# Starting values of the three cross-batch handshake semaphores (input load, final result, output store) and their seeding before the batch loop

A Trainium2 kernel in raw Bass, reviewed for correctness before it was run.

## The reference

~~~python
import numpy as np
import jax
import jax.numpy as jnp
def _softmax(x, axis=-1):
    return jax.nn.softmax(x, axis=axis)
def _gelu(x):
    return jax.nn.gelu(x, approximate=True)
def _silu(x):
    return jax.nn.silu(x)
def _sigmoid(x):
    return jax.nn.sigmoid(x)
def _layernorm(x, axis=-1, eps=1e-05):
    m = jnp.mean(x, axis=axis, keepdims=True)
    v = jnp.var(x, axis=axis, keepdims=True)
    return (x - m) / jnp.sqrt(v + eps)
def _scatter_add(tgt, idx, src, axis=0):
    return tgt.at[idx].add(src)
def _segment_sum(src, seg, n):
    return jax.ops.segment_sum(src, seg, n)
kernel_name = 'mk_sandwich_d2_jaxref_r8_5611af'
def setup_inputs(seed: int=0):
    np.random.seed(seed)
    _w = jnp.asarray
    def _L0_attn_setup():
        import jax, jax.numpy as jnp
        import numpy as np
        B, S, E, H, P = (2, 256, 128, 16, 256)
        HD = E // H
        key = jax.random.key(seed)
        ks = jax.random.split(key, 10)
        std = E ** (-0.5)
        x = jax.random.normal(ks[0], (B, S, E), jnp.float32)
        Wq = jax.random.normal(ks[1], (E, E), jnp.float32) * std
        Wk = jax.random.normal(ks[2], (E, E), jnp.float32) * std
        Wv = jax.random.normal(ks[3], (E, E), jnp.float32) * std
        Wo = jax.random.normal(ks[4], (E, E), jnp.float32) * std
        rel_key = jax.random.normal(ks[5], (P, HD), jnp.float32) * 0.02
        z = jnp.zeros((E,), jnp.float32)
        return {'x': x, 'Wq': Wq, 'bq': z, 'Wk': Wk, 'bk': z, 'Wv': Wv, 'bv': z, 'Wo': Wo, 'bo': z, 'rel_key': rel_key}
    _L0_attn_in = _L0_attn_setup()
    def _L0_ffn_setup():
        import jax, jax.numpy as jnp
        import numpy as np
        DIM = 128
        HIDDEN = 384
        SCALE = 1.0 / 127.0
        def _dequant(w_int, dtype):
            return w_int.astype(dtype) * jnp.asarray(SCALE, dtype)
        key = jax.random.key(seed)
        k_x, k_g, k_u, k_d = jax.random.split(key, 4)
        x = jax.random.normal(k_x, (4, 256, DIM), dtype=jnp.float32)
        w_gate = jax.random.randint(k_g, (HIDDEN, DIM), -127, 128, dtype=jnp.int32)
        w_up = jax.random.randint(k_u, (HIDDEN, DIM), -127, 128, dtype=jnp.int32)
        w_down = jax.random.randint(k_d, (DIM, HIDDEN), -127, 128, dtype=jnp.int32)
        return {'x': x, 'w_gate': w_gate, 'w_up': w_up, 'w_down': w_down}
    _L0_ffn_in = _L0_ffn_setup()
    def _L1_attn_setup():
        import jax, jax.numpy as jnp
        import numpy as np
        EMBED_DIM = 128
        NUM_HEADS = 16
        def quat_norm(q, eps=1e-06):
            r, i, j, k = jnp.split(q, 4, axis=-1)
            n = jnp.sqrt(r * r + i * i + j * j + k * k + eps)
            return jnp.concatenate([r / n, i / n, j / n, k / n], axis=-1)
        def quat_linear(x, W, b):
            B, T, D = x.shape
            D4 = D // 4
            xs = x.reshape(B, T, 4, D4)
            A = jnp.einsum('btcd,wdo->btcwo', xs, W) + b
            r = A[:, :, 0, 0] - A[:, :, 1, 1] - A[:, :, 2, 2] - A[:, :, 3, 3]
            i = A[:, :, 1, 0] + A[:, :, 0, 1] + A[:, :, 3, 2] - A[:, :, 2, 3]
            j = A[:, :, 2, 0] - A[:, :, 3, 1] + A[:, :, 0, 2] + A[:, :, 1, 3]
            k = A[:, :, 3, 0] + A[:, :, 2, 1] - A[:, :, 1, 2] + A[:, :, 0, 3]
            return jnp.concatenate([r, i, j, k], axis=-1)
        key = jax.random.key(seed)
        ks = jax.random.split(key, 10)
        B, T, D = (2, 256, EMBED_DIM)
        D4 = D // 4
        s = 0.02
        x = jax.random.normal(ks[0], (B, T, D), dtype=jnp.float32)
        def proj(kw, kb):
            W = jax.random.normal(kw, (4, D4, D4), dtype=jnp.float32) * s
            b = jax.random.normal(kb, (4, D4), dtype=jnp.float32) * s
            return (W, b)
        qW, qb = proj(ks[1], ks[2])
        kW, kb = proj(ks[3], ks[4])
        vW, vb = proj(ks[5], ks[6])
        oW, ob = proj(ks[7], ks[8])
        J = jax.random.normal(ks[9], (D,), dtype=jnp.float32) * 0.01
        return {'x': x, 'qW': qW, 'qb': qb, 'kW': kW, 'kb': kb, 'vW': vW, 'vb': vb, 'oW': oW, 'ob': ob, 'J': J}
    _L1_attn_in = _L1_attn_setup()
    def _L1_ffn_setup():
        import jax, jax.numpy as jnp
        import numpy as np
        NUM_EXPERTS = 8
        TOP_K = 2
        key = jax.random.key(seed)
        ks = jax.random.split(key, 6)
        B, S, D, F = (2, 256, 128, 512)
        E = NUM_EXPERTS
        sd = 1.0 / np.sqrt(D)
        sf = 1.0 / np.sqrt(F)
        return {'x': jax.random.normal(ks[0], (B, S, D), dtype=jnp.float32), 'gate_w': jax.random.normal(ks[1], (E, D), dtype=jnp.float32) * sd, 'w1': jax.random.uniform(ks[2], (F, E, D), dtype=jnp.float32, minval=-sd, maxval=sd), 'b1': jax.random.uniform(ks[3], (E, F), dtype=jnp.float32, minval=-sd, maxval=sd), 'w2': jax.random.uniform(ks[4], (D, E, F), dtype=jnp.float32, minval=-sf, maxval=sf), 'b2': jax.random.uniform(ks[5], (E, D), dtype=jnp.float32, minval=-sf, maxval=sf)}
    _L1_ffn_in = _L1_ffn_setup()
    _d = {'L0_attn_x': _L0_attn_in['x'], 'L0_attn_Wq': _L0_attn_in['Wq'], 'L0_attn_bq': _L0_attn_in['bq'], 'L0_attn_Wk': _L0_attn_in['Wk'], 'L0_attn_bk': _L0_attn_in['bk'], 'L0_attn_Wv': _L0_attn_in['Wv'], 'L0_attn_bv': _L0_attn_in['bv'], 'L0_attn_Wo': _L0_attn_in['Wo'], 'L0_attn_bo': _L0_attn_in['bo'], 'L0_attn_rel_key': _L0_attn_in['rel_key'], 'L0_ffn_w_gate': _L0_ffn_in['w_gate'], 'L0_ffn_w_up': _L0_ffn_in['w_up'], 'L0_ffn_w_down': _L0_ffn_in['w_down'], 'L1_attn_qW': _L1_attn_in['qW'], 'L1_attn_qb': _L1_attn_in['qb'], 'L1_attn_kW': _L1_attn_in['kW'], 'L1_attn_kb': _L1_attn_in['kb'], 'L1_attn_vW': _L1_attn_in['vW'], 'L1_attn_vb': _L1_attn_in['vb'], 'L1_attn_oW': _L1_attn_in['oW'], 'L1_attn_ob': _L1_attn_in['ob'], 'L1_attn_J': _L1_attn_in['J'], 'L1_ffn_gate_w': _L1_ffn_in['gate_w'], 'L1_ffn_w1': _L1_ffn_in['w1'], 'L1_ffn_b1': _L1_ffn_in['b1'], 'L1_ffn_w2': _L1_ffn_in['w2'], 'L1_ffn_b2': _L1_ffn_in['b2']}
    _x0 = _d['L0_attn_x']
    _d['L0_attn_x'] = jax.random.normal(jax.random.fold_in(jax.random.key(seed), 1), (4, 512, 128), dtype=_x0.dtype)
    del _x0
    return _d
def reference(L0_attn_x, L0_attn_Wq, L0_attn_bq, L0_attn_Wk, L0_attn_bk, L0_attn_Wv, L0_attn_bv, L0_attn_Wo, L0_attn_bo, L0_attn_rel_key, L0_ffn_w_gate, L0_ffn_w_up, L0_ffn_w_down, L1_attn_qW, L1_attn_qb, L1_attn_kW, L1_attn_kb, L1_attn_vW, L1_attn_vb, L1_attn_oW, L1_attn_ob, L1_attn_J, L1_ffn_gate_w, L1_ffn_w1, L1_ffn_b1, L1_ffn_w2, L1_ffn_b2):
    def _L0_attn_ref(x, Wq, bq, Wk, bk, Wv, bv, Wo, bo, rel_key):
        import jax, jax.numpy as jnp
        import numpy as np
        B, S, E, H, P = (2, 256, 128, 16, 256)
        HD = E // H
        b, s, e = x.shape
        p, hd = rel_key.shape
        h = e // hd
        scale = hd ** (-0.5)
        def split_heads(t):
            return t.reshape(b, s, h, hd).transpose(0, 2, 1, 3)
        q = split_heads(x @ Wq + bq)
        k = split_heads(x @ Wk + bk)
        v = split_heads(x @ Wv + bv)
        scores = jnp.einsum('bhid,bhjd->bhij', q, k)
        rel = jnp.einsum('bhid,pd->bhip', q, rel_key)
        i = jnp.arange(s)[:, None]
        j = jnp.arange(s)[None, :]
        rel_idx = jnp.clip(j - i + p - 1, 0, p - 1)
        bias = jnp.take_along_axis(rel, jnp.broadcast_to(rel_idx[None, None], (b, h, s, s)), axis=3)
        causal = j <= i
        logits = jnp.where(causal[None, None], (scores + bias) * scale, -jnp.inf)
        attn = jax.nn.softmax(logits, axis=-1)
        out = jnp.einsum('bhij,bhjd->bhid', attn, v)
        out = out.transpose(0, 2, 1, 3).reshape(b, s, e)
        return out @ Wo + bo
    def _L0_ffn_ref(x, w_gate, w_up, w_down):
        import jax, jax.numpy as jnp
        import numpy as np
        DIM = 128
        HIDDEN = 384
        SCALE = 1.0 / 127.0
        def _dequant(w_int, dtype):
            return w_int.astype(dtype) * jnp.asarray(SCALE, dtype)
        wg = _dequant(w_gate, x.dtype)
        wu = _dequant(w_up, x.dtype)
        wd = _dequant(w_down, x.dtype)
        gate = jnp.einsum('bsd,hd->bsh', x, wg)
        up = jnp.einsum('bsd,hd->bsh', x, wu)
        h = jax.nn.silu(gate) * up
        return jnp.einsum('bsh,dh->bsd', h, wd)
    def _L1_attn_ref(x, qW, qb, kW, kb, vW, vb, oW, ob, J):
        import jax, jax.numpy as jnp
        import numpy as np
        EMBED_DIM = 128
        NUM_HEADS = 16
        def quat_norm(q, eps=1e-06):
            r, i, j, k = jnp.split(q, 4, axis=-1)
            n = jnp.sqrt(r * r + i * i + j * j + k * k + eps)
            return jnp.concatenate([r / n, i / n, j / n, k / n], axis=-1)
        def quat_linear(x, W, b):
            B, T, D = x.shape
            D4 = D // 4
            xs = x.reshape(B, T, 4, D4)
            A = jnp.einsum('btcd,wdo->btcwo', xs, W) + b
            r = A[:, :, 0, 0] - A[:, :, 1, 1] - A[:, :, 2, 2] - A[:, :, 3, 3]
            i = A[:, :, 1, 0] + A[:, :, 0, 1] + A[:, :, 3, 2] - A[:, :, 2, 3]
            j = A[:, :, 2, 0] - A[:, :, 3, 1] + A[:, :, 0, 2] + A[:, :, 1, 3]
            k = A[:, :, 3, 0] + A[:, :, 2, 1] - A[:, :, 1, 2] + A[:, :, 0, 3]
            return jnp.concatenate([r, i, j, k], axis=-1)
        B, T, D = x.shape
        H = NUM_HEADS
        Dh = D // H
        scale = Dh ** (-0.5)
        q = quat_norm(quat_linear(x, qW, qb))
        k = quat_norm(quat_linear(x, kW, kb))
        v = quat_linear(x, vW, vb)
        q_ = q.reshape(B, T, H, Dh)
        k_ = k.reshape(B, T, H, Dh)
        v_ = v.reshape(B, T, H, Dh)
        scores = jnp.einsum('bthd,bshd->bhts', q_, k_) * scale
        scores = scores + jnp.mean(jnp.sin(J[:T])) * 0.1
        attn = jax.nn.softmax(scores, axis=-1)
        out = jnp.einsum('bhts,bshd->bthd', attn, v_).reshape(B, T, D)
        return quat_linear(out, oW, ob)
    def _L1_ffn_ref(x, gate_w, w1, b1, w2, b2):
        import jax, jax.numpy as jnp
        import numpy as np
        NUM_EXPERTS = 8
        TOP_K = 2
        logits = jnp.einsum('bsd,ed->bse', x, gate_w)
        probs = jax.nn.softmax(logits, axis=-1)
        topk_probs, topk_idx = jax.lax.top_k(probs, TOP_K)
        oh = jax.nn.one_hot(topk_idx, NUM_EXPERTS, dtype=x.dtype)
        h = jnp.einsum('bsd,fed,bske->bskf', x, w1, oh)
        h = h + jnp.take(b1, topk_idx, axis=0)
        h = jax.nn.gelu(h)
        y = jnp.einsum('bskf,def,bske->bskd', h, w2, oh)
        y = y + jnp.take(b2, topk_idx, axis=0)
        out = jnp.sum(y * topk_probs[..., None], axis=-2)
        return out
    x = L0_attn_x
    x = x + _layernorm(_L0_attn_ref(_layernorm(x, axis=-1), L0_attn_Wq, L0_attn_bq, L0_attn_Wk, L0_attn_bk, L0_attn_Wv, L0_attn_bv, L0_attn_Wo, L0_attn_bo, L0_attn_rel_key), axis=-1)
    x = x + _layernorm(_L0_ffn_ref(_layernorm(x, axis=-1), L0_ffn_w_gate, L0_ffn_w_up, L0_ffn_w_down), axis=-1)
    x = x + _layernorm(_L1_attn_ref(_layernorm(x, axis=-1), L1_attn_qW, L1_attn_qb, L1_attn_kW, L1_attn_kb, L1_attn_vW, L1_attn_vb, L1_attn_oW, L1_attn_ob, L1_attn_J), axis=-1)
    x = x + _layernorm(_L1_ffn_ref(_layernorm(x, axis=-1), L1_ffn_gate_w, L1_ffn_w1, L1_ffn_b1, L1_ffn_w2, L1_ffn_b2), axis=-1)
    return x
_drawn_inputs = setup_inputs
def setup_inputs(seed=0):
    import zlib
    import numpy as np
    out = dict(_drawn_inputs(seed))
    spreads = {'L0_attn_bq': (0.0, 0.1),
     'L0_attn_bk': (0.0, 0.8),
     'L0_attn_bv': (0.0, 0.1),
     'L0_attn_bo': (0.0, 0.1)}
    factors = {'L1_attn_qb': 4.001, 'L1_attn_kb': 4.626, 'L1_attn_J': 8.0}
    for name, (base, spread) in spreads.items():
        noise = np.random.default_rng([zlib.crc32(name.encode()), seed]).standard_normal(out[name].shape)
        drawn = base * np.exp(spread * noise) if base else spread * noise
        out[name] = jnp.asarray(drawn.astype(out[name].dtype))
    for name, factor in factors.items():
        out[name] = (out[name] * factor).astype(out[name].dtype)
    return out
~~~

## The kernel before

This version passed the check below.

Parts that the change does not touch are left out, as marked.

~~~python
import numpy as np
import concourse.bass as bass
from concourse import mybir
from contextlib import ExitStack
class Signal:
    def __init__(self, sem, per, base=0):
        self.sem, self.per, self.base = sem, per, base
    def at(self, batch, n):
        return batch * self.per + (self.base + n)
def build_sandwich(nc, X, Wq, bq, Wk, bk, Wv, bv, Wo, bo, rel_key, w_gate, w_up, w_down,
                   qW, qb, kW, kb, vW, vb, oW, ob, J, gate_w, w1, b1, w2, b2, out):
    f32, i32, u32 = mybir.dt.float32, mybir.dt.int32, mybir.dt.uint32
    ALU = mybir.AluOpType
    ACT = mybir.ActivationFunctionType
    AXX = mybir.AxisListType.X
    B, S, E = X.shape
    P = 128
    T = S // P
    NREL, D = rel_key.shape
    H = E // D
    QB = P // H
    NQB = S // QB
    QPT = P // QB
    RR = QB * D
    HID = w_gate.shape[0]
    FT = HID // P
    NF, NE, _ = w1.shape
    MF = NF // P
    QD = E // 4
    SCALE = float(D) ** -0.5
    DEQ = 1.0 / 127.0
    LN_EPS, QN_EPS = 1e-5, 1e-6
    MASKED = -1e30
    TWO_PI = 2.0 * np.pi
    NB = 4
    ctx = ExitStack()
    with ctx:
        nc.disable_value_cache = True
        def sb(name, shape, dt=f32):
            return ctx.enter_context(nc.sbuf_tensor(name, shape, dt))
        def sem(name):
            return ctx.enter_context(nc.semaphore(name))
        ident = sb("ident", [P, P])
        ones = sb("ones", [1, P])
        head_mask = sb("head_mask", [P, H])
        query_mask = sb("query_mask", [P, QB])
        same_part = sb("same_part", [P, P])
        signs = sb("signs", [P, 4])
        eps_col = sb("eps_col", [P, 2])
        spare = sb("spare", [P, 1])
        expert_no = sb("expert_no", [P, NE])
        toep = sb("toep", [RR + QB, S])
        rel_rows = sb("rel_rows", [RR, NREL])
        w_qkvo = sb("w_qkvo", [P, 4, P])
        q_bias = sb("q_bias", [P, 1])
        k_bias = sb("k_bias", [P, 1])
        wq_rep = sb("wq_rep", [P, H // 2, 2, QB, D])
        q_bias_rep = sb("q_bias_rep", [P, H // 2])
        bias_rows = sb("bias_rows", [1, 2, P])
        rel_in = sb("rel_in", [P, NREL // P, D])
        wgT = sb("wgT", [P, HID])
        wuT = sb("wuT", [P, HID])
        wdT = sb("wdT", [P, FT, P])
        w_quat = sb("w_quat", [P, 4, 4, QD])
        qbias_in = sb("qbias_in", [1, 4, 4, QD])
        qbias_row = sb("qbias_row", [1, 4, 4, QD])
        qbias_col = sb("qbias_col", [P, 2])
        j_row = sb("j_row", [1, P])
        j_turn = sb("j_turn", [1, P])
        j_sum = sb("j_sum", [1, 1])
        j_bias = sb("j_bias", [P, 1])
        w1T = sb("w1T", [P, NE, NF])
        w2T = sb("w2T", [P, MF, NE, P])
        gateT = sb("gateT", [P, NE])
        b1T = sb("b1T", [P, MF, NE])
        b2_sb = sb("b2_sb", [NE, P])
        x_in = sb("x_in", [P, T, E])
        x = sb("x", [P, T, E])
        x_out = sb("x_out", [P, T, E])
        stats = sb("stats", [P, T, 6])
        moments = sb("moments", [P, T, 2])
        rstd = sb("rstd", [P, T])
        xn = sb("xn", [P, T, E])
        xnT = sb("xnT", [P, S])
        qT = sb("qT", [P, S])
        kT = sb("kT", [P, S])
        v_ones = sb("v_ones", [P, T, H, D + 1])
        q_wide = sb("q_wide", [P, NQB * H * QB])
        q_rel = sb("q_rel", [RR + QB, NQB, H, QB])
        probs = sb("probs", [P, NB, S])
        pT_all = sb("pT_all", [P, (2 * T - 1) * H * P])
        neg_max = sb("neg_max", [P, 8])
        den = sb("den", [P, T, H])
        attn = xn
        attnT = xnT
        q_wide0 = q_wide[:].rearrange("p (n h i) -> p n h i", h=H, i=QB)
        q_wide2 = q_wide[:].rearrange("p (h s) -> p h s", h=H)
        pT_flat = pT_all[:]
        pT_odd = (T - 1) * H * P
        probsT = [pT_flat[:, 0:pT_odd].rearrange("p (c h i) -> p c h i", c=T - 1, h=H),
                  pT_flat[:, pT_odd:].rearrange("p (c h i) -> p c h i", c=T, h=H)]
        w1_in = pT_flat[:, 0:MF * NE * P].rearrange("p (m e d) -> p m e d", m=MF, e=NE)
        w2_in = pT_flat[:, MF * NE * P:2 * MF * NE * P].rearrange("p (e f) -> p e f", e=NE)
        o0 = 2 * MF * NE * P
        wi_in = pT_flat[:, o0:o0 + 3 * HID].bitcast(i32).rearrange("p (w n) -> p w n", w=3)
        wf_in = pT_flat[:, o0 + 3 * HID:o0 + 6 * HID].rearrange("p (w n) -> p w n", w=3)
        b1_in = pT_flat[0:NE, o0 + 6 * HID:o0 + 6 * HID + NF]
        gate_in = pT_flat[0:NE, o0 + 6 * HID + NF:o0 + 6 * HID + NF + P]
        rel_rep = pT_flat[:, o0 + 6 * HID + NF + P:o0 + 6 * HID + NF + P + RR * NREL // P].rearrange(
            "p (a i d) -> p a i d", a=NREL // P, i=QB)
        head_probs = pT_flat[:, 0:2 * T * S].rearrange("p (a t s) -> p a t s", a=2, t=T)
        lin = pT_flat[:, 2 * T * S:2 * T * S + 2 * S].rearrange("p (w s) -> p w s", w=2)
        lin_sq = pT_flat[:, 2 * T * S + 2 * S:2 * T * S + 4 * S].rearrange("p (w s) -> p w s", w=2)
        hid_e = pT_flat[:, 0:FT * S].rearrange("p (f s) -> p f s", f=FT)
        hid = pT_flat[:, FT * S:2 * FT * S].rearrange("p (f s) -> p f s", f=FT)
        moe_h = pT_flat[:, 0:2 * MF * S].rearrange("p (a f s) -> p a f s", a=2, f=MF)
        acc = pT_flat[:, 2 * MF * S:2 * MF * S + T * E].rearrange("p (t d) -> p t d", t=T)
        router = sb("router", [P, T, NE])
        router_e = sb("router_e", [P, T, NE])
        router_s = sb("router_s", [P, T, 2])
        top8 = sb("top8", [P, T, 8])
        top_idx = sb("top_idx", [P, T, 8], u32)
        top_idx_f = sb("top_idx_f", [P, T, 8])
        gates = sb("gates", [P, T, NE])
        gates2 = sb("gates2", [P, T, NE])
        gates_T = sb("gates_T", [NE, T, P])
        ps = ctx.enter_context(nc.psum_tensor("ps", [P, 8, 512], f32))
        ld_attn, ld_ffn, ld_quat, ld_moe = sem("ld_attn"), sem("ld_ffn"), sem("ld_quat"), sem("ld_moe")
        toep_dma = sem("toep_dma")
        pool_step = sem("pool_step")
        consts_ready = sem("consts_ready")
        prep_done = sem("prep_done")
        prep_act = sem("prep_act")
        prep_dve = sem("prep_dve")
        rep_ready = sem("rep_ready")
        wf_ready = sem("wf_ready")
        prep_chain = sem("prep_chain")
        j_ready = sem("j_ready")
        toep_base = sem("toep_base")
        qb_ready = sem("qb_ready")
        x_loaded = Signal(sem("x_loaded"), 16)
        x_copied = Signal(sem("x_copied"), 1)
        x_final = Signal(sem("x_final"), 1)
        x_stored = Signal(sem("x_stored"), 16)
        dve_step = Signal(sem("dve_step"), 42)
        xn_ready = Signal(sem("xn_ready"), 4 * T)
        xnT_ps = Signal(sem("xnT_ps"), 4)
        xnT_ready = Signal(sem("xnT_ready"), 4)
        y_ready = Signal(sem("y_ready"), 3)
        proj_ps = Signal(sem("proj_ps"), 6)
        proj_copied = Signal(sem("proj_copied"), 8)
        qrel_ps = Signal(sem("qrel_ps"), H // 2)
        qrel_ready = Signal(sem("qrel_ready"), H // 2)
        qwide_ready = Signal(sem("qwide_ready"), T)
        probs_zero = Signal(sem("probs_zero"), 1)
        scores_ready = Signal(sem("scores_ready"), NQB)
        max_ready = Signal(sem("max_ready"), NQB)
        exp_ready = Signal(sem("exp_ready"), NQB)
        pT_ps = Signal(sem("pT_ps"), NQB)
        pT_dve = Signal(sem("pT_dve"), NQB // 2)
        pT_act = Signal(sem("pT_act"), NQB // 2)
        av_ps = Signal(sem("av_ps"), T)
        attn_ready = Signal(sem("attn_ready"), T + 2)
        attnT_ps = Signal(sem("attnT_ps"), T + 1)
        attnT_ready = Signal(sem("attnT_ready"), T + 1)
        gu_ps = Signal(sem("gu_ps"), 2 * FT)
        ge_ready = Signal(sem("ge_ready"), FT)
        hid_ready = Signal(sem("hid_ready"), FT)
        norm_ps = Signal(sem("norm_ps"), 2)
        qnorm_ready = Signal(sem("qnorm_ready"), 2)
        var_ready = Signal(sem("var_ready"), 8)
        rstd_ready = Signal(sem("rstd_ready"), 8)
        act_step = Signal(sem("act_step"), 10)
        qk_ready = Signal(sem("qk_ready"), 2)
        qwide2_ready = Signal(sem("qwide2_ready"), H)
        s2_ready = Signal(sem("s2_ready"), 2 * H)
        e2_ready = Signal(sem("e2_ready"), 2 * H)
        av2_ps = Signal(sem("av2_ps"), H)
        router_ps = Signal(sem("router_ps"), 1)
        router_in = Signal(sem("router_in"), 1)
        router_exp = Signal(sem("router_exp"), 1)
        gates_ready = Signal(sem("gates_ready"), 1)
        gatesT_ps = Signal(sem("gatesT_ps"), 1)
        gatesT_ready = Signal(sem("gatesT_ready"), 1)
        accb_ps = Signal(sem("accb_ps"), 1)
        moe_h_ps = Signal(sem("moe_h_ps"), NE * MF)
        moe_h_ready = Signal(sem("moe_h_ready"), NE * MF)
        moe_y_ps = Signal(sem("moe_y_ps"), NE)
        moe_y_used = Signal(sem("moe_y_used"), NE)
        MATS = [qW, kW, vW, oW]
        QBIAS = [qb, kb, vb, ob]
        PREP_BANKS = 8
        block = ctx.enter_context(nc.Block())
        @block.sync
        def _(sp):
            n = 0
            for j, w in enumerate((Wq, Wk, Wv, Wo)):
                sp.dma_start(w_qkvo[:, j, :], w).then_inc(ld_attn, 16)
            sp.dma_start(q_bias[:], bq.rearrange("(p a) -> p a", a=1)).then_inc(ld_attn, 16)
            sp.dma_start(k_bias[:], bk.rearrange("(p a) -> p a", a=1)).then_inc(ld_attn, 16)
            sp.dma_start(bias_rows[:, 0, :], bv.rearrange("(a p) -> a p", a=1)).then_inc(ld_attn, 16)
            sp.dma_start(bias_rows[:, 1, :], bo.rearrange("(a p) -> a p", a=1)).then_inc(ld_attn, 16)
            sp.dma_start(rel_in[:], rel_key.rearrange("(a p) d -> p a d", p=P)).then_inc(ld_attn, 16)
            for hh in range(2):
                for i in range(QB):
                    r = hh * RR + i * D
                    sp.dma_start(q_bias_rep[r:r + D, :],
                                 bq.rearrange("(c z d) -> z d c", z=2, d=D)[hh],
                                 allow_slow_non_contiguous=True).then_inc(ld_attn, 16)
            sp.dma_start(wi_in[:, 0, :].rearrange("p (f d) -> p f d", f=FT),
                         w_gate.rearrange("(f p) d -> p f d", p=P)).then_inc(ld_ffn, 16)
            sp.dma_start(wi_in[:, 1, :].rearrange("p (f d) -> p f d", f=FT),
                         w_up.rearrange("(f p) d -> p f d", p=P)).then_inc(ld_ffn, 16)
            sp.dma_start(wi_in[:, 2, :], w_down).then_inc(ld_ffn, 16)
            sp.dma_start(w1_in, w1.rearrange("(m p) e d -> p m e d", p=P)).then_inc(ld_moe, 16)
            sp.dma_start(w2_in, w2).then_inc(ld_moe, 16)
            sp.wait_ge(toep_base, 2)
            for i in range(QB):
                c = S - QB - NREL + 1 + i
                sp.dma_start(toep[i * D:(i + 1) * D, c:c + NREL],
                             rel_rows[i * D:(i + 1) * D, :]).then_inc(toep_dma, 16)
            with sp.Fori(0, B) as b:
                sp.wait_ge(x_copied.sem, x_copied.at(b, 0))
                sp.dma_start(x_in[:], X[bass.ds(b, 1)].rearrange("a (t p) e -> p (a t) e", p=P)
                             ).then_inc(x_loaded.sem, 16)
            sp.wait_ge(x_stored.sem, 16 * B)
        @block.gpsimd
        def _(pool):
            done = [0]
            def step(ins):
                done[0] += 1
                ins.then_inc(pool_step, 1)
                pool.wait_ge(pool_step, done[0])
            step(pool.memset(ident[:], 0.0))
            step(pool.affine_select(out=ident[:], in_=ident[:], compare_op=ALU.not_equal, fill=1.0,
                                    base=0, pattern=[[-1, P]], channel_multiplier=1))
            step(pool.memset(ones[:], 1.0))
            step(pool.memset(eps_col[:, 0:1], LN_EPS))
            step(pool.memset(eps_col[:, 1:2], QN_EPS))
            step(pool.memset(head_mask[:], SCALE))
            step(pool.affine_select(out=head_mask[:], in_=head_mask[:], compare_op=ALU.is_ge, fill=0.0,
                                    base=0, pattern=[[-D, H]], channel_multiplier=1))
            step(pool.affine_select(out=head_mask[:], in_=head_mask[:], compare_op=ALU.is_ge, fill=0.0,
                                    base=D - 1, pattern=[[D, H]], channel_multiplier=-1))
            step(pool.memset(query_mask[:], SCALE))
            for r in (0, RR):
                m = query_mask[r:r + RR, :]
                step(pool.affine_select(out=m, in_=m, compare_op=ALU.is_ge, fill=0.0,
                                        base=0, pattern=[[-D, QB]], channel_multiplier=1))
                step(pool.affine_select(out=m, in_=m, compare_op=ALU.is_ge, fill=0.0,
                                        base=D - 1, pattern=[[D, QB]], channel_multiplier=-1))
            step(pool.memset(same_part[:], 0.0))
            for k in range(-3, 4):
                step(pool.affine_select(out=same_part[:], in_=same_part[:], compare_op=ALU.not_equal, fill=1.0,
                                        base=k * QD, pattern=[[-1, P]], channel_multiplier=1))
            step(pool.memset(signs[:], 1.0))
            for c, part in ((1, 0), (2, 0), (3, 0), (2, 1), (3, 2), (1, 3)):
                step(pool.memset(signs[c * QD:(c + 1) * QD, part:part + 1], -1.0))
            step(pool.iota(expert_no[:], [[1, NE]], base=0, channel_multiplier=0,
                           allow_small_or_imprecise_dtypes=True))
            step(pool.memset(v_ones[:], 1.0))
            step(pool.memset(toep[RR:RR + QB, :], 0.0))
            step(pool.affine_select(out=toep[RR:RR + QB, :], in_=toep[RR:RR + QB, :], compare_op=ALU.is_ge,
                                    fill=MASKED, base=S - QB, pattern=[[-1, S]], channel_multiplier=1))
            rows = q_rel[RR:RR + QB, :, :, :].rearrange("p n h i -> p (n h) i")
            step(pool.memset(rows, 0.0))
            pool.affine_select(out=rows, in_=rows, compare_op=ALU.not_equal, fill=1.0, base=0,
                               pattern=[[0, NQB * H], [-1, QB]], channel_multiplier=1
                               ).then_inc(consts_ready, 1)
            with pool.Fori(0, B) as b:
                pool.wait_ge(proj_copied.sem, proj_copied.at(b, 1))
                for t in range(T):
                    if t == 1:
                        pool.memset(probs[:], 0.0).then_inc(probs_zero.sem, 1)
                    blocks = slice(t * QPT, (t + 1) * QPT)
                    q_in = qT[:, t * P:(t + 1) * P].rearrange("p (n i) -> p n i", i=QB)
                    pool.tensor_tensor(
                        out=q_wide0[:, blocks, :, :],
                        in0=q_in.unsqueeze(2).broadcast_to([P, QPT, H, QB]),
                        in1=head_mask[:].unsqueeze(1).unsqueeze(3).broadcast_to([P, QPT, H, QB]),
                        op=ALU.mult).then_inc(qwide_ready.sem, 1)
        def prep_groups():
            yield ("rel", None)
            yield ("gate_up", 0)
            yield ("gate_up", 1)
            yield ("down", 2)
            yield ("small", None)
            for e in range(NE):
                yield ("w1", e)
                yield ("w2", e)
        groups = list(prep_groups())
        first_moe = 4
        def prep_copy(eng, copy, which):
            for n, (kind, a) in enumerate(groups):
                if n % 2 != which:
                    continue
                eng.wait_ge(prep_done, n + 1)
                bank = ps[:, n % PREP_BANKS, :]
                if kind == "rel":
                    last = copy(rel_rows[:], bank[0:RR, 0:NREL])
                elif kind == "gate_up":
                    last = copy((wgT, wuT)[a][:], bank[:, 0:HID])
                elif kind == "down":
                    last = copy(wdT[:], bank[:, 0:FT * P].rearrange("p (f d) -> p f d", f=FT))
                elif kind == "small":
                    copy(gateT[:], bank[:, 0:NE])
                    last = copy(b1T[:], bank[:, NE:NE + MF * NE].rearrange("p (m e) -> p m e", m=MF))
                elif kind == "w1":
                    last = copy(w1T[:, a, :], bank[:, :])
                else:
                    last = copy(w2T[:, :, a, :], bank[:, :].rearrange("p (m d) -> p m d", m=MF))
                last.then_inc((prep_act, prep_dve)[which], 1)
        def copies(n):
            return (n // 2 + 1, 0) if n % 2 == 0 else (0, n // 2 + 1)
        @block.scalar
        def _(act):
            for m, w in enumerate(MATS):
                for c in range(4):
                    for part in range(4):
                        act.dma_start(w_quat[c * QD:(c + 1) * QD, m, part, :], w[c ^ part]
                                      ).then_inc(ld_quat, 16)
            for m, w in enumerate(QBIAS):
                act.dma_start(qbias_in[:, m, :, :], w.rearrange("(a w) o -> a w o", a=1)).then_inc(ld_quat, 16)
# ... lines 324 to 334 left out
            with act.Fori(0, B) as b:
# ... lines 336 to 374 left out
                for n in range(NQB):
# ... lines 376 to 378 left out
                    L = QB * (n + 1)
# ... lines 380 to 393 left out
                token_rstd()
                transposed(2)
                for w in range(2):
                    act.wait_ge(proj_ps.sem, proj_ps.at(b, 3 + w + 1))
                    nc.scalar.activation(lin[:, w, :], ps[:, w, :], ACT.Identity,
                                         bias=qbias_col[:, w:w + 1]).then_inc(proj_copied.sem, 1)
                    nc.scalar.activation(lin_sq[:, w, :], ps[:, w, :], ACT.Square,
                                         bias=qbias_col[:, w:w + 1]).then_inc(proj_copied.sem, 1)
                act.wait_ge(proj_ps.sem, proj_ps.at(b, 6))
                nc.scalar.activation(v_ones[:, :, :, 0:D],
                                     ps[:, 2, :].rearrange("p (t h d) -> p t h d", t=T, d=D),
                                     ACT.Copy).then_inc(proj_copied.sem, 1)
                for w in range(2):
                    act.wait_ge(norm_ps.sem, norm_ps.at(b, w + 1))
                    inv_sqrt(lin_sq[:, w, :], ps[:, 3 + w, :], eps_col[:, 1:2]).then_inc(qnorm_ready.sem, 1)
                for h in range(H):
                    for a in range(2):
                        act.wait_ge(s2_ready.sem, s2_ready.at(b, 2 * h + a + 1))
                        if h >= 2:
                            act.wait_ge(av2_ps.sem, av2_ps.at(b, h - 1))
                        nc.scalar.activation(head_probs[:, h % 2, 2 * a:2 * a + 2, :],
                                             ps[:, 2 * a:2 * a + 2, :], ACT.Exp, bias=j_bias[:]
                                             ).then_inc(e2_ready.sem, 1)
                act.wait_ge(attnT_ps.sem, attnT_ps.at(b, T + 1))
                nc.scalar.activation(attnT[:], ps[:, 6, :], ACT.Copy).then_inc(attnT_ready.sem, 1)
                token_rstd()
                transposed(3)
                act.wait_ge(router_in.sem, router_in.at(b, 1))
                nc.scalar.activation(router_e[:], router[:], ACT.Exp).then_inc(router_exp.sem, 1)
                act.wait_ge(gatesT_ps.sem, gatesT_ps.at(b, 1))
                nc.scalar.activation(gates_T[:], ps[0:NE, 7, :].rearrange("p (t s) -> p t s", t=T), ACT.Copy
                                     ).then_inc(gatesT_ready.sem, 1)
                for e in range(NE):
                    for m in range(MF):
                        n = e * MF + m
                        act.wait_ge(moe_h_ps.sem, moe_h_ps.at(b, n + 1))
                        if e >= 2 and m == 0:
                            act.wait_ge(moe_y_ps.sem, moe_y_ps.at(b, e - 1))
                        nc.scalar.activation(moe_h[:, e % 2, m, :], ps[:, n % NB, :], ACT.Gelu_apprx_tanh,
                                             bias=b1T[:, m, e:e + 1]).then_inc(moe_h_ready.sem, 1)
                token_rstd()
                assert norms[0] == var_ready.per and logs[0] == act_step.per
                act.wait_ge(x_final.sem, x_final.at(b, 1))
                act.dma_start(out[bass.ds(b, 1)].rearrange("a (t p) e -> p (a t) e", p=P), x_out[:]
                              ).then_inc(x_stored.sem, 16)
        @block.vector
        def _(dve):
            chain = [0]
            def prep(ins):
                chain[0] += 1
                ins.then_inc(prep_chain, 1)
                dve.wait_ge(prep_chain, chain[0])
            dve.wait_ge(ld_attn, (9 + 2 * QB) * 16)
            nc.vector.tensor_copy(rel_rep, rel_in[:].unsqueeze(2).broadcast_to([P, NREL // P, QB, D])
                                  ).then_inc(rep_ready, 1)
            for z in range(2):
                nc.vector.tensor_copy(wq_rep[:, :, z, :, :],
                                      w_qkvo[:, 0, :].rearrange("p (c z d) -> p c z d", z=2, d=D)[:, :, z, :]
                                      .unsqueeze(2).broadcast_to([P, H // 2, QB, D])).then_inc(rep_ready, 1)
            dve.wait_ge(ld_ffn, 3 * 16)
            nc.vector.tensor_scalar(wf_in, wi_in, DEQ, None, ALU.mult).then_inc(wf_ready, 1)
            prep_copy(dve, lambda o, i: nc.vector.tensor_copy(o, i), 1)
            dve.wait_ge(prep_act, 1)
            nc.vector.tensor_copy(toep[0:RR, 0:NREL], rel_rows[:, 0:1].broadcast_to([RR, NREL])
                                  ).then_inc(toep_base, 1)
            nc.vector.tensor_copy(toep[0:RR, NREL:S], rel_rows[:, NREL - 1:NREL].broadcast_to([RR, S - NREL])
                                  ).then_inc(toep_base, 1)
            dve.wait_ge(ld_quat, (4 * 16 + 5) * 16)
            dve.wait_ge(consts_ready, 1)
            wq_all = w_quat[:].rearrange("p m c o -> p m (c o)")
            for m in range(4):
                nc.vector.tensor_tensor(out=w_quat[:, m, :, :], in0=w_quat[:, m, :, :],
                                        in1=signs[:].unsqueeze(2).broadcast_to([P, 4, QD]),
                                        op=ALU.mult).then_inc(qb_ready, 1)
            SIGN = {0: "+---", 1: "+++-", 2: "+-++", 3: "++-+"}
            for w in range(1, 4):
                for part in range(4):
                    src = qbias_in[:, :, 0, :] if w == 1 else qbias_row[:, :, part, :]
                    ins = nc.vector.tensor_tensor(out=qbias_row[:, :, part, :], in0=src,
                                                  in1=qbias_in[:, :, w, :],
                                                  op=ALU.add if SIGN[part][w] == "+" else ALU.subtract)
                    if w < 3:
                        prep(ins)
                    else:
                        ins.then_inc(qb_ready, 1)
            BIG = 1.5 * 2.0 ** 23
            c1 = 6.28125
            c2 = float(np.float32(TWO_PI - c1))
            prep(nc.vector.tensor_scalar(j_turn[:], j_row[:], 1.0 / TWO_PI, BIG, ALU.mult, ALU.add))
            prep(nc.vector.tensor_scalar(j_turn[:], j_turn[:], BIG, None, ALU.subtract))
            prep(nc.vector.scalar_tensor_tensor(out=j_row[:], in0=j_turn[:], scalar=-c1, in1=j_row[:],
                                                op0=ALU.mult, op1=ALU.add))
            prep(nc.vector.scalar_tensor_tensor(out=j_row[:], in0=j_turn[:], scalar=-c2, in1=j_row[:],
                                                op0=ALU.mult, op1=ALU.add))
            PI_IN = float(np.nextafter(np.float32(np.pi), np.float32(0)))
            nc.vector.tensor_scalar(j_row[:], j_row[:], PI_IN, -PI_IN, ALU.min, ALU.max).then_inc(j_ready, 1)
            dve.wait_ge(j_ready, 5)
            with dve.Fori(0, B) as b:
                count, norms = [0], [0]
                def step(ins):
                    count[0] += 1
                    ins.then_inc(dve_step.sem, 1)
                    dve.wait_ge(dve_step.sem, dve_step.at(b, count[0]))
                def carry_wait():
                    nc.vector.tensor_copy(spare[:], ident[:, 0:1])
                def moments_of(src):
                    for t in range(T):
                        last = nc.vector.bn_stats(stats[:, t, :], src[:, t, :])
                    step(last)
                    carry_wait()
                    for t in range(T):
                        last = nc.vector.bn_aggr(moments[:, t, :], stats[:, t, :])
                    last.then_inc(var_ready.sem, 1)
                    norms[0] += 1
                    dve.wait_ge(rstd_ready.sem, rstd_ready.at(b, norms[0]))
                def norm_in(k):
                    moments_of(x)
                    for t in range(T):
                        nc.vector.tensor_scalar(xn[:, t, :], x[:, t, :], moments[:, t, 0:1], rstd[:, t:t + 1],
                                                ALU.subtract, ALU.mult).then_inc(xn_ready.sem, 1)
                def norm_out(y, dst):
                    moments_of(y)
                    for t in range(T):
                        last = nc.vector.tensor_scalar(xn[:, t, :], y[:, t, :], moments[:, t, 0:1],
                                                       rstd[:, t:t + 1], ALU.subtract, ALU.mult)
                    step(last)
                    return nc.vector.tensor_tensor(out=dst[:], in0=x[:], in1=xn[:], op=ALU.add)
                y_bank = ps[:, 7, :].rearrange("p (t e) -> p t e", t=T)
                dve.wait_ge(x_loaded.sem, x_loaded.at(b, 16))
                dve.wait_ge(x_final.sem, x_final.at(b, 0))
                nc.vector.tensor_copy(x[:], x_in[:]).then_inc(x_copied.sem, 1)
                dve.wait_ge(x_copied.sem, x_copied.at(b, 1))
                norm_in(0)
                for c in range(H // 2):
                    dve.wait_ge(qrel_ps.sem, qrel_ps.at(b, c + 1))
                    for hh in range(2):
                        rows = slice(hh * RR, (hh + 1) * RR)
                        last = nc.vector.scalar_tensor_tensor(
                            out=q_rel[0:RR, :, 2 * c + hh, :],
                            in0=ps[rows, 3 + c % 3, :].rearrange("p (n i) -> p n i", i=QB),
                            scalar=q_bias_rep[rows, c:c + 1],
                            in1=query_mask[rows, :].unsqueeze(1).broadcast_to([RR, NQB, QB]),
                            op0=ALU.add, op1=ALU.mult)
                    last.then_inc(qrel_ready.sem, 1)
                def copy_pT(n):
                    dve.wait_ge(pT_ps.sem, pT_ps.at(b, n + 1))
                    t, c = n // QPT, n // QPT + 1
                    if t >= 2:
                        dve.wait_ge(av_ps.sem, av_ps.at(b, t - 1))
                    nc.vector.tensor_copy(
                        probsT[t % 2][:, 0:c, :, (n % QPT) * QB:(n % QPT + 1) * QB],
                        ps[:, 4 + n % 2, 0:c * P].rearrange("p (c h i) -> p c h i", h=H, i=QB)
                    ).then_inc(pT_dve.sem, 1)
                def divide_out(t):
                    dve.wait_ge(av_ps.sem, av_ps.at(b, t + 1))
                    o = ps[:, 6, 0:H * (D + 1)].rearrange("p (h d) -> p h d", d=D + 1)
                    step(nc.vector.reciprocal(den[:, t, :], o[:, :, D]))
                    nc.vector.tensor_tensor(out=attn[:, t, :].rearrange("p (h d) -> p h d", d=D),
                                            in0=o[:, :, 0:D],
                                            in1=den[:, t, :].unsqueeze(2).broadcast_to([P, H, D]),
                                            op=ALU.mult).then_inc(attn_ready.sem, 1)
                for n in range(NQB):
                    dve.wait_ge(scores_ready.sem, scores_ready.at(b, n + 1))
                    if n >= 8:
                        dve.wait_ge(exp_ready.sem, exp_ready.at(b, n - 7))
                    nc.vector.tensor_reduce(neg_max[:, n % 8:n % 8 + 1], ps[:, n % NB, 0:QB * (n + 1)],
                                            axis=AXX, op=ALU.max, negate=True).then_inc(max_ready.sem, 1)
                    if n >= 3 and (n - 3) % 2 == 0:
                        copy_pT(n - 3)
                    if n >= QPT and n % QPT == 5:
                        divide_out(n // QPT - 1)
                copy_pT(NQB - 2)
                divide_out(T - 1)
                dve.wait_ge(y_ready.sem, y_ready.at(b, 1))
                step(norm_out(y_bank, x))
                norm_in(1)
                for f in range(FT):
                    dve.wait_ge(ge_ready.sem, ge_ready.at(b, f + 1))
                    step(nc.vector.tensor_scalar(hid_e[:, f, :], hid_e[:, f, :], 1.0, None, ALU.add))
                    step(nc.vector.reciprocal(hid_e[:, f, :], hid_e[:, f, :]))
                    step(nc.vector.tensor_tensor(out=hid_e[:, f, :], in0=hid_e[:, f, :], in1=ps[:, f, :],
                                                 op=ALU.mult))
                    dve.wait_ge(gu_ps.sem, gu_ps.at(b, 2 * f + 2))
                    nc.vector.tensor_tensor(out=hid[:, f, :], in0=hid_e[:, f, :], in1=ps[:, 3 + f, :],
                                            op=ALU.mult).then_inc(hid_ready.sem, 1)
                dve.wait_ge(y_ready.sem, y_ready.at(b, 2))
                step(norm_out(y_bank, x))
                norm_in(2)
                for w in range(2):
                    dve.wait_ge(qnorm_ready.sem, qnorm_ready.at(b, w + 1))
                    nc.vector.tensor_tensor(out=(qT, kT)[w][:], in0=lin[:, w, :], in1=lin_sq[:, w, :],
                                            op=ALU.mult).then_inc(qk_ready.sem, 1)
                dve.wait_ge(qk_ready.sem, qk_ready.at(b, 2))
                for h in range(H):
                    nc.vector.tensor_scalar(q_wide2[:, h, :], qT[:], head_mask[:, h:h + 1], None,
# ... lines 589 to 632 left out
                for e in range(NE):
# ... lines 634 to 639 left out
                    dve.wait_ge(moe_y_used.sem, moe_y_used.at(b, e + 1))
                dve.wait_ge(x_stored.sem, x_stored.at(b, 0))
                norm_out(acc, x_out).then_inc(x_final.sem, 1)
                assert count[0] == dve_step.per, count[0]
        @block.tensor
        def _(pe):
# ... lines 646 to 694 left out
            with pe.Fori(0, B) as b:
# ... lines 696 to 718 left out
                def scores(n):
# ... lines 720 to 723 left out
                    L = QB * (n + 1)
# ... lines 725 to 857 left out
_INS = ['L0_attn_x', 'L0_attn_Wq', 'L0_attn_bq', 'L0_attn_Wk', 'L0_attn_bk', 'L0_attn_Wv', 'L0_attn_bv',
# ... lines 859 to 861 left out
def kernel(**inputs):
# ... lines 863 to 868 left out
    for name in _INS:
        a = _np.ascontiguousarray(inputs[name])
        arrays[f"in_{name}_dram"] = a
        args.append(nc.dram_tensor(f"in_{name}_dram", a.shape, _mybir.dt.from_np(a.dtype), kind="ExternalInput").ap())
    shape = _np.shape(inputs['L0_attn_x'])
    o = nc.dram_tensor("out_dram", shape, _mybir.dt.float32, kind="ExternalOutput").ap()
# ... lines 875 to 878 left out
~~~

## The change

The load, compute and store handshakes that carry over from one batch to the next get a nonzero starting count, so that every wait in the first trip is met by a real increment instead of by an empty semaphore. `x_copied`, `x_final` and `x_stored` take a `base` of 1, 1 and 16. VectorE supplies those counts with three small memsets once its weight preparation is finished. SyncE's closing wait is raised by the same 16.

~~~diff
--- before.py
+++ after.py
@@ -138,11 +138,11 @@
         j_ready = sem("j_ready")
         toep_base = sem("toep_base")
         qb_ready = sem("qb_ready")
         x_loaded = Signal(sem("x_loaded"), 16)
-        x_copied = Signal(sem("x_copied"), 1)
-        x_final = Signal(sem("x_final"), 1)
-        x_stored = Signal(sem("x_stored"), 16)
+        x_copied = Signal(sem("x_copied"), 1, base=1)
+        x_final = Signal(sem("x_final"), 1, base=1)
+        x_stored = Signal(sem("x_stored"), 16, base=16)
         dve_step = Signal(sem("dve_step"), 42)
         xn_ready = Signal(sem("xn_ready"), 4 * T)
         xnT_ps = Signal(sem("xnT_ps"), 4)
         xnT_ready = Signal(sem("xnT_ready"), 4)
@@ -222,9 +222,9 @@
             with sp.Fori(0, B) as b:
                 sp.wait_ge(x_copied.sem, x_copied.at(b, 0))
                 sp.dma_start(x_in[:], X[bass.ds(b, 1)].rearrange("a (t p) e -> p (a t) e", p=P)
                              ).then_inc(x_loaded.sem, 16)
-            sp.wait_ge(x_stored.sem, 16 * B)
+            sp.wait_ge(x_stored.sem, 16 * (B + 1))
         @block.gpsimd
         def _(pool):
             done = [0]
             def step(ins):
@@ -487,8 +487,11 @@
                                                 op0=ALU.mult, op1=ALU.add))
             PI_IN = float(np.nextafter(np.float32(np.pi), np.float32(0)))
             nc.vector.tensor_scalar(j_row[:], j_row[:], PI_IN, -PI_IN, ALU.min, ALU.max).then_inc(j_ready, 1)
             dve.wait_ge(j_ready, 5)
+            nc.vector.memset(spare[:], 0.0).then_inc(x_copied.sem, 1)
+            nc.vector.memset(spare[:], 0.0).then_inc(x_final.sem, 1)
+            nc.vector.memset(spare[:], 0.0).then_inc(x_stored.sem, 16)
             with dve.Fori(0, B) as b:
                 count, norms = [0], [0]
                 def step(ins):
                     count[0] += 1
~~~

## The check

The check is the build for the chip, then a run in the instruction-level simulator with its race detector on. The run must end, and the outputs must be finite and agree with the reference within bounds. The ways it can end:

A. it passes
B. a data race: two accesses to the same memory (SBUF, PSUM or DRAM) that nothing orders, a PSUM bank conflict among them
C. a semaphore race: a wait that different increments can meet, or an increment or clear that is not ordered with a wait and can change what the wait sees
D. deadlock or hang: instructions wait on each other for ever, whether the build finds the cycle, the simulator stops, or the run times out
E. NaN or inf turns up in an output or on the way
F. wrong values: finite, but they differ from the reference by more than the check allows
G. a read of memory that was never written or still holds another tile's data, or an access out of bounds
H. the build refuses the kernel: no space, an operand or instruction that the hardware rules do not allow, or a check of the builder such as low-precision accumulation
I. the chip stops the program with an error

## The review, before the run

**Counts for `x_copied` (base 1, per 1).** SyncE waits for `at(b, 0)` = b+1. The count there is the seed plus b copies. After the copy of trip b the count is b+2, which is `at(b, 1)`, VectorE's own wait. The copy of trip b needs the load of trip b, so it cannot run ahead of SyncE's wait. Exactly one set of increments meets each wait.

**Counts for `x_final` (base 1, per 1).** VectorE waits for b+1 at the head of the trip, and ScalarE waits for b+2 before the store. The final add brings the count to b+2. VectorE cannot finish trip b+1 without ScalarE's `rstd_ready`, which ScalarE posts after its trip-b wait. Safe.

**Counts for `x_stored` (base 16, per 16).**
- `dve.wait_ge(x_stored.sem, x_stored.at(b, 0))` asks for 16(b+1): 16, 32, 48, 64 with B = 4.
- The seed gives 16 and each finished store adds 16.
- The store of trip b is issued only after `x_final` of trip b, which follows this wait. Its partial increments therefore cannot satisfy the wait early.
- SyncE's end wait is 16·5 = 80 = 16 + 4·16, which is the total. Without that edit it would have ended one store early.

**Mixed producers.** `x_stored` is now raised by VectorE and by ScalarE's DMA. The order is a chain: seed, VectorE's wait for 16, `x_final`, ScalarE's wait, DMA. `j_ready` is waited to 5 while the VectorE code shown raises it once. A semaphore with several producers therefore probably already exists in the passing version.

**Deadlock.** The first x load now waits for the end of VectorE's preparation.
- That preparation needs `ld_attn`, `ld_ffn`, `prep_done`, `prep_act`, `ld_quat`, `consts_ready` and `j_ready`.
- SyncE issues all its weight loads and the `toep` copies before its loop. Its one earlier wait, `toep_base` 2, is met by VectorE before the seeds.
- `j_ready` was already required before VectorE's loop, so no preparation step can depend on VectorE's loop.
- No cycle is visible. The cost is a later first load.

**Buffers.**
- `x_in`, `x` and `x_out` keep their former ordering, since every threshold and count moved by the same amount.
- `spare` is only written in the visible code, so its zero value cannot reach a result.
- The memsets write fp32 `[P, 1]`, a legal shape and dtype.
- `carry_wait` writes `spare` in the first norm only after the `x_copied`, `x_final` and `dve_step` waits, which lie behind the memsets.
- Numerics are unchanged.

**Doubtful places.**
1. Three consecutive `nc.vector.memset(spare[:], 0.0)` write the same bytes with no wait between them. VectorE is a strict FIFO and all three write the same value, so the result is fixed. A detector that demands a completed semaphore for same-engine write-after-write would still report it. The danger the Trainium skill measures (VectorE page) is same-engine read-after-write, and nothing here reads `spare`. The kernel does guard even a same-engine write-after-read with `x_final.at(b, 0)`, so this is not fully closed.
2. `.then_inc(x_stored.sem, 16)` sits on a compute instruction. The Trainium skill's key constraints give compute increments as 1, and its DMA page asks for a dedicated semaphore that is 0 at first DMA use. Here it is 16 at the first store. The arithmetic holds, but a builder or simulator check on either rule would refuse it.
3. Elided lines could use a literal threshold on these semaphores. Every visible user goes through `.at`, apart from the end wait, which was edited.

The place that deserves the least trust is the group of three seeding memsets, for the shared target and for the increment of 16.

Chances: A 0.50, B 0.18, C 0.11, D 0.03, E 0.01, F 0.01, G 0.01, H 0.13, I 0.02.

Forecast: A.

## The result

The version failed with a data race.

~~~text
RaceCondition: Single-core race (core 0)
WRITE(spare) without proper synchronization with prior op WRITE(spare) which is DVE instruction #38, but this WRITE is only synchronized with DVE instructions through #37.
Prior Instruction I-2149 : DVE Memset wait:S[j_ready]>=5 out=[dt.float32@spare_set:[[1, 128], [1, 1]]] mode=Const constant=0  update:S[x_copied]++1
Current Instruction I-2150 : DVE Memset out=[dt.float32@spare_set:[[1, 128], [1, 1]]] mode=Const constant=0  update:S[x_final]++1
~~~

## The repair

A later version passed the same check. Against the failing version:

~~~diff
--- before.py
+++ after.py
@@ -41,19 +41,19 @@
         def sem(name):
             return ctx.enter_context(nc.semaphore(name))
         ident = sb("ident", [P, P])
         ones = sb("ones", [1, P])
         head_mask = sb("head_mask", [P, H])
         query_mask = sb("query_mask", [P, QB])
         same_part = sb("same_part", [P, P])
         signs = sb("signs", [P, 4])
         eps_col = sb("eps_col", [P, 2])
-        spare = sb("spare", [P, 1])
+        spare = sb("spare", [P, 4])
         expert_no = sb("expert_no", [P, NE])
         toep = sb("toep", [RR + QB, S])
         rel_rows = sb("rel_rows", [RR, NREL])
         w_qkvo = sb("w_qkvo", [P, 4, P])
         q_bias = sb("q_bias", [P, 1])
         k_bias = sb("k_bias", [P, 1])
         wq_rep = sb("wq_rep", [P, H // 2, 2, QB, D])
         q_bias_rep = sb("q_bias_rep", [P, H // 2])
         bias_rows = sb("bias_rows", [1, 2, P])
@@ -482,29 +482,29 @@
             prep(nc.vector.tensor_scalar(j_turn[:], j_row[:], 1.0 / TWO_PI, BIG, ALU.mult, ALU.add))
             prep(nc.vector.tensor_scalar(j_turn[:], j_turn[:], BIG, None, ALU.subtract))
             prep(nc.vector.scalar_tensor_tensor(out=j_row[:], in0=j_turn[:], scalar=-c1, in1=j_row[:],
                                                 op0=ALU.mult, op1=ALU.add))
             prep(nc.vector.scalar_tensor_tensor(out=j_row[:], in0=j_turn[:], scalar=-c2, in1=j_row[:],
                                                 op0=ALU.mult, op1=ALU.add))
             PI_IN = float(np.nextafter(np.float32(np.pi), np.float32(0)))
             nc.vector.tensor_scalar(j_row[:], j_row[:], PI_IN, -PI_IN, ALU.min, ALU.max).then_inc(j_ready, 1)
             dve.wait_ge(j_ready, 5)
-            nc.vector.memset(spare[:], 0.0).then_inc(x_copied.sem, 1)
-            nc.vector.memset(spare[:], 0.0).then_inc(x_final.sem, 1)
-            nc.vector.memset(spare[:], 0.0).then_inc(x_stored.sem, 16)
+            nc.vector.memset(spare[:, 1:2], 0.0).then_inc(x_copied.sem, 1)
+            nc.vector.memset(spare[:, 2:3], 0.0).then_inc(x_final.sem, 1)
+            nc.vector.memset(spare[:, 3:4], 0.0).then_inc(x_stored.sem, 16)
             with dve.Fori(0, B) as b:
                 count, norms = [0], [0]
                 def step(ins):
                     count[0] += 1
                     ins.then_inc(dve_step.sem, 1)
                     dve.wait_ge(dve_step.sem, dve_step.at(b, count[0]))
                 def carry_wait():
-                    nc.vector.tensor_copy(spare[:], ident[:, 0:1])
+                    nc.vector.tensor_copy(spare[:, 0:1], ident[:, 0:1])
                 def moments_of(src):
                     for t in range(T):
                         last = nc.vector.bn_stats(stats[:, t, :], src[:, t, :])
                     step(last)
                     carry_wait()
                     for t in range(T):
                         last = nc.vector.bn_aggr(moments[:, t, :], stats[:, t, :])
                     last.then_inc(var_ready.sem, 1)
                     norms[0] += 1
~~~

## Which parts matter

Each of these was run through the same check:

- only the part of the repair at lines 50 to 50 (from `spare = sb("spare", [P, 1])`) of the failing version: was refused by the build ("AssertionError: tensor_copy free size mismatch: AP[0] has 4 elements per partition, AP[1] has 1 elements per partition /   line 529, in _: norm_in(0) /   line 513, in norm_in: moments_of(x)")
- only the part of the repair at lines 491 to 493 (from `nc.vector.memset(spare[:], 0.0).then_inc(x_copied.sem, 1)`) of the failing version: was refused by the build ("IndexError: slice (Some(1), Some(2), None) for dimension 1 is out of range [0, 1] for [128, 1] /   line 878, in kernel: build_sandwich(nc, *args, o) /   line 439, in build_sandwich: @block.vector")
- only the part of the repair at lines 501 to 501 (from `nc.vector.tensor_copy(spare[:], ident[:, 0:1])`) of the failing version: failed with a data race, as before
- the repair without its part at lines 50 to 50 (from `spare = sb("spare", [P, 1])`) of the failing version: was refused by the build ("IndexError: slice (Some(1), Some(2), None) for dimension 1 is out of range [0, 1] for [128, 1] /   line 878, in kernel: build_sandwich(nc, *args, o) /   line 439, in build_sandwich: @block.vector")
- the repair without its part at lines 491 to 493 (from `nc.vector.memset(spare[:], 0.0).then_inc(x_copied.sem, 1)`) of the failing version: failed with a data race, as before
- the repair without its part at lines 501 to 501 (from `nc.vector.tensor_copy(spare[:], ident[:, 0:1])`) of the failing version: was refused by the build ("AssertionError: tensor_copy free size mismatch: AP[0] has 4 elements per partition, AP[1] has 1 elements per partition /   line 529, in _: norm_in(0) /   line 513, in norm_in: moments_of(x)")

## Why

**The cause.** The fault lies in the three seeding lines that the change adds before VectorE's batch loop:

`nc.vector.memset(spare[:], 0.0).then_inc(x_copied.sem, 1)`
`nc.vector.memset(spare[:], 0.0).then_inc(x_final.sem, 1)`
`nc.vector.memset(spare[:], 0.0).then_inc(x_stored.sem, 16)`

Each writes all of `spare`, which is `[P, 1]`, so all three write the same bytes. The only wait near them is `dve.wait_ge(j_ready, 5)`, ahead of the first. Nothing stands between the first and second, or between the second and third.

**How the message arises.**
1. The tool's prior instruction is I-2149. It carries `wait:S[j_ready]>=5` and `update:S[x_copied]++1`, so it is the first memset, counted as DVE instruction #38.
2. The VectorE instruction before it, ahead of the `j_ready` wait, is the clamp of `j_row`, which raises `j_ready`. The `j_ready` wait fits the covered range "through #37".
3. The current instruction is I-2150. It carries `update:S[x_final]++1` and no wait, so it is the second memset.
4. It is therefore synchronised only through #37, while #38 writes the same 128 elements. Program order on one engine does not count as synchronisation here.

The first memset does raise `x_copied`, but VectorE first waits on that semaphore inside the loop. The increment therefore cannot order the second memset. The third memset has the same defect against the second, but the message names only the first pair.

The changed thresholds play no part. The values of `base` and the end wait `16 * (B + 1)` are the same in the version that passed.

**The repair.** The memsets go to `spare[:, 1:2]`, `spare[:, 2:3]` and `spare[:, 3:4]`. The writes are then disjoint, so nothing is left to order. This removes the conflict itself and does not hide it from the detector. The semaphore updates are unchanged.

**What the part runs decide.**
- The repair without the memset lines still fails with the data race. Those lines carry the cure.
- The memset lines alone are refused, because slice 1 to 2 is out of range for `[128, 1]`. Widening to `spare = sb("spare", [P, 4])` makes room for them.
- Widening without the edit to `carry_wait` is refused with "tensor_copy free size mismatch". The `spare[:, 0:1]` there fits the copy to `ident[:, 0:1]`.
- The `carry_wait` edit alone fails with the race as before.

So one part cures, and the other two let it build.

**Not settled.** No run shows whether `carry_wait`, left on a column shared with a memset, would race. The waits on `x_copied`, `x_final` and `dve_step` before it suggest not. A wait after each of the first two memsets, on the semaphore it raises, should also order the writes (not run).

## On a chip

Harm from the overlapping writes is unlikely: all three memsets write 0.0 and no visible line reads `spare`, so the bytes are the same in any order, and each semaphore update belongs to its own instruction. The Trainium skill's VectorE page measures the danger of same-engine reads after writes, which no visible line makes of `spare`; no chip run is shown. The passing simulator run does not settle the two rules that the review cites, a compute increment of 1 and a DMA semaphore that is 0 at first DMA use; the repaired version still departs from both on `x_stored`.

## The review in hindsight

The review found the exact place, named it as least trusted, and said a detector demanding a completed semaphore "would still report it". It then gave B only 0.18 and chose A.

The step given too much weight is "VectorE is a strict FIFO and all three write the same value, so the result is fixed". That answers whether the output changes. The check also asks whether something orders the two writes, and equal values do not answer that.

The code pointed the other way. In the version that passed, VectorE waits on its own semaphores between dependent instructions: `prep(...)` around the first four `j_turn` and `j_row` steps, and `step(...)` around the `hid_e` chain. `dve.wait_ge(x_final.sem, x_final.at(b, 0))` even orders a write after a read on the same engine. The review cited that last line as evidence and still left the suspicion open. An open suspicion backed by the kernel's own habits should have outweighed A.

The semaphore counts were right: the repaired version keeps the same thresholds and passes. It also keeps the increment of 16 on a memset, so the 0.13 given to H on that ground was not borne out by this check.

## What to carry to other kernels

When instructions are added only to raise semaphores, check the bytes they write as carefully as the counts they add. For a check like this one, two VectorE writes to the same bytes need a wait that covers the first write, or an explicit drain, between them, or separate destinations, even when both write the same constant and nothing reads it. The race detector run here did not accept same-engine program order as ordering. If a scratch tile is widened to separate the writes, recheck every other user of the whole tile for its shape.
